# A change to a kernel

A Trainium2 kernel in raw Bass. Each change is traced through the code before it is run; then its result is given, and at the end why.

## The inputs

From the reference program:

~~~python
kernel_name = 'mk_seq_postln_d1_jaxref_r8_f9eae1'
_drawn_inputs = setup_inputs
def setup_inputs(seed: int=0):
    np.random.seed(seed)
    _w = jnp.asarray
    def _L0_attn_setup():
        import jax, jax.numpy as jnp
        import numpy as np
        import math
        B, S, HID = (2, 500, 128)
        H, W, STRIDE = (16, 64, 32)
        D = HID // H
        key = jax.random.key(seed)
        ks = jax.random.split(key, 10)
        std = 0.02
        inp = {'hidden_states': jax.random.normal(ks[0], (B, S, HID), dtype=jnp.float32), 'Wq': jax.random.normal(ks[1], (HID, HID), dtype=jnp.float32) * std, 'bq': jnp.zeros((HID,), dtype=jnp.float32), 'Wk': jax.random.normal(ks[2], (HID, HID), dtype=jnp.float32) * std, 'bk': jnp.zeros((HID,), dtype=jnp.float32), 'Wv': jax.random.normal(ks[3], (HID, HID), dtype=jnp.float32) * std, 'bv': jnp.zeros((HID,), dtype=jnp.float32), 'Wo': jax.random.normal(ks[4], (HID, HID), dtype=jnp.float32) * std, 'bo': jnp.zeros((HID,), dtype=jnp.float32), 'pos_bias': jax.random.normal(ks[5], (H, W, W), dtype=jnp.float32) * std}
        return inp
    _L0_attn_in = _L0_attn_setup()
    def _L0_ffn_setup():
        import jax, jax.numpy as jnp
        import numpy as np
        TOP_K = 2
        key = jax.random.key(seed)
        k0, k1, k2, k3, k4 = jax.random.split(key, 5)
        B, S, D, H, E = (4, 256, 128, 256, 8)
        x = jax.random.normal(k0, (B, S, D), dtype=jnp.float32)
        router_w = jax.random.normal(k1, (E, D), dtype=jnp.float32) * D ** (-0.5)
        w_gate = jax.random.normal(k2, (E, D, H), dtype=jnp.float32) * D ** (-0.5)
        w_up = jax.random.normal(k3, (E, D, H), dtype=jnp.float32) * D ** (-0.5)
        w_down = jax.random.normal(k4, (E, H, D), dtype=jnp.float32) * H ** (-0.5)
        return {'x': x, 'router_w': router_w, 'w_gate': w_gate, 'w_up': w_up, 'w_down': w_down}
    _L0_ffn_in = _L0_ffn_setup()
    _d = {'L0_attn_hidden_states': _L0_attn_in['hidden_states'], 'L0_attn_Wq': _L0_attn_in['Wq'], 'L0_attn_bq': _L0_attn_in['bq'], 'L0_attn_Wk': _L0_attn_in['Wk'], 'L0_attn_bk': _L0_attn_in['bk'], 'L0_attn_Wv': _L0_attn_in['Wv'], 'L0_attn_bv': _L0_attn_in['bv'], 'L0_attn_Wo': _L0_attn_in['Wo'], 'L0_attn_bo': _L0_attn_in['bo'], 'L0_attn_pos_bias': _L0_attn_in['pos_bias'], 'L0_ffn_router_w': _L0_ffn_in['router_w'], 'L0_ffn_w_gate': _L0_ffn_in['w_gate'], 'L0_ffn_w_up': _L0_ffn_in['w_up'], 'L0_ffn_w_down': _L0_ffn_in['w_down']}
    _x0 = _d['L0_attn_hidden_states']
    _d['L0_attn_hidden_states'] = jax.random.normal(jax.random.fold_in(jax.random.key(seed), 1), (32, 256, 128), dtype=_x0.dtype)
    del _x0
    return _d
def setup_inputs(seed=0):
    import zlib
    import numpy as np
    out = dict(_drawn_inputs(seed))
    spreads = {'L0_attn_bq': (0.0, 0.8),
     'L0_attn_bk': (0.0, 2.0),
     'L0_attn_bv': (0.0, 0.1),
     'L0_attn_bo': (0.0, 0.1)}
    factors = {'L0_attn_Wq': 7.716, 'L0_attn_Wk': 7.525, 'L0_attn_pos_bias': 26.638}
    for name, (base, spread) in spreads.items():
        noise = np.random.default_rng([zlib.crc32(name.encode()), seed]).standard_normal(out[name].shape)
        drawn = base * np.exp(spread * noise) if base else spread * noise
        out[name] = jnp.asarray(drawn.astype(out[name].dtype))
    for name, factor in factors.items():
        out[name] = (out[name] * factor).astype(out[name].dtype)
    return out
~~~

## The kernel

This version passes the check below. Parts that the changes do not touch are left out, as marked.

~~~python
from contextlib import ExitStack
import math
import concourse.bass as bass
from concourse import mybir
F32 = mybir.dt.float32
F32R = mybir.dt.float32r
F16 = mybir.dt.float16
BF16 = mybir.dt.bfloat16
U32 = mybir.dt.uint32
I32 = mybir.dt.int32
ALU = mybir.AluOpType
ACT = mybir.ActivationFunctionType
AX_X = mybir.AxisListType.X
P = 128
B, S, DM = 32, 256, 128
H, W, STRIDE = 16, 64, 32
D = DM // H
E, HID = 8, 256
WIDE = DM + E
EPS = 1e-5
EULER = 2.718281828459045
SCALE = 1.0 / float(D) ** 0.5
STEPS = B // 2
TOK = 2 * S
TT = TOK // P
CHUNKS = B * S // TOK
HALF = 256
HT = HALF // P
N_TOK = B * S
TOP = 2
ROW = DM + 2
PARTS = N_TOK // HALF
REGION = N_TOK + HALF
FULL = TOP * N_TOK // HALF
SPARE = E - 1
SLOT_CHUNKS = FULL + SPARE
KNOWN = STEPS - 4
# ... lines 38 to 49 stand in the diff
UNITS = [(0, 64), (128, 192), (256, 320), (384, 448), (32, 96), (160, 416), (288, 352)]
NU = len(UNITS)
SHARES = [(1.0, 0.5), (0.5, 0.5), (0.5, 1.0 / 3.0), (2.0 / 3.0, 1.0)]
TURNS = NU + 2
def share(first_token):
    w = (first_token % S) // STRIDE
    return 0 if w == 0 else 3 if w == 6 else 2 if w == 5 else 1
def place(j, g):
    return 8 * (j // 2) + 2 * g + j % 2
def build(nc, x, wq, bq, wk, bk, wv, bv, wo, bo, bias, bias_t, rw_t, wg, wu, wd, out):
    scratch = nc.dram_tensor("scratch", (2, 2, 4, C, D * G, TOK), F16, kind="Internal").ap()
    slots = nc.dram_tensor("slots", (E * REGION + SPARE * HALF, ROW), F32, kind="Internal").ap()
    results = nc.dram_tensor("results", (TOP * N_TOK + (E + SPARE) * HALF, DM), F32, kind="Internal").ap()
    results_steps = results[0:TOP * N_TOK, :].rearrange("(i p t c) d -> i p (t c d)", t=TT, p=P, c=TOP)
    x_steps = x.rearrange("b s d -> (b s) d").rearrange("(i t p) d -> i p t d", t=TT, p=P)
    out_steps = out.rearrange("b s d -> (b s) d").rearrange("(i p t) d -> i p (t d)", t=TT, p=P)
    with ExitStack() as ctx:
        def sb(name, shape, dt=F32):
            return ctx.enter_context(nc.sbuf_tensor(name, shape, dt))
        def sem(name):
            return ctx.enter_context(nc.semaphore(name))
        both = ctx.enter_context(nc.psum_tensor("both", [P, 2, 512], F32))
        bank = [both[:, i, :] for i in range(2)]
        quarter_ps = both[:, :, :].rearrange("p b (h c) -> p (b h) c", h=2)
        score_ps = ctx.enter_context(nc.psum_tensor("score_ps", [P, 2, 512], F32))
        scoret_ps = ctx.enter_context(nc.psum_tensor("scoret_ps", [P, 2, 512], F32))
        o_ps = ctx.enter_context(nc.psum_tensor("o_ps", [P, 512], F32))
        ctx_ps = ctx.enter_context(nc.psum_tensor("ctx_ps", [P, 512], F32))
# ... lines 78 to 84 left out
        w_v, w_o = (sb(n, [P, WIDE]) for n in ("w_v", "w_o"))
# ... lines 86 to 97 left out
        result_at = [sb(f"result_at{n}", [P, HT], U32) for n in range(RBUF)]
        expert_at, first_at = sb("expert_at", [P, SLOT_CHUNKS], I32), sb("first_at", [P, SLOT_CHUNKS], I32)
        attention = ExitStack()
        def sb(name, shape, dt=F32):
            return attention.enter_context(nc.sbuf_tensor(name, shape, dt))
# ... lines 103 to 125 left out
        mean_logit = sb("mean_logit", [P, TT, E])
        logit, top = sb("logit", [P, TT, E]), sb("top", [P, TT, E])
        top_at = sb("top_at", [P, TT, E], U32)
        top_f = sb("top_f", [P, TT, TOP])
        neg_top, expo, expo1 = (sb(n, [P, TOP * TT]) for n in ("neg_top", "expo", "expo1"))
        gate2 = sb("gate2", [P, TT, TOP])
        gsum, ginv = sb("gsum", [P, TT]), sb("ginv", [P, TT])
        pick = sb("pick", [P, TOP, TT, E])
        member = sb("member", [P, TT + 1, E], BF16)
        slot_of = sb("slot_of", [P, TT, E])
        picked = sb("picked", [P, TOP, TT, E])
        slot_f = sb("slot_f", [P, TOP * TT])
        def reuse(tile, taken_up, *shape):
            n = math.prod(shape)
            part = tile[:, taken_up[0]:taken_up[0] + n]
            taken_up[0] += n
            return part.rearrange("p (a b) -> p a b", b=shape[1]) if len(shape) == 2 else part
        products_in = ExitStack()
        blocks = products_in.enter_context(nc.sbuf_tensor("blocks", [P, 2, 2, G, 4, TOK], F16))
        stack = products_in.enter_context(nc.sbuf_tensor("stack", [P, 2, 2, G, TOK], F16))
        final_y = blocks[:, :, :, :, :, :].rearrange("p m n g j t -> p (m n g j t)").bitcast(F32).rearrange(
            "p (n t c d) -> p n t c d", t=TT, c=TOP, d=DM)
        products_in.close()
# ... lines 149 to 155 stand in the diff
        fill = sb("fill", [P, E, HT, ROW])
        early, wide, turned = [0], [0], [0]
        qk_free = qk_f[:, :, :].rearrange("p n t -> p (n t)")
        hl_free = qk_hl[:, :, :, :].rearrange("p n h t -> p (n h t)").bitcast(F32)
        xt_free = xt_sb[:, 0, :]
        region, marks, upto, number = (reuse(qk_free, early, *n) for n in ((E,), (E, PARTS), (E, E), (FIRST, E)))
        taken, full, cum, jump, ahead, rem, rise = (reuse(qk_free, early, E) for _ in range(7))
        first_of = reuse(qk_free, early, E + 1)
        over, at_most, summed = (reuse(hl_free, wide, *n) for n in ((E, PARTS), (E, E), (E, E)))
        past = reuse(hl_free, wide, FIRST, E)
        jumps = reuse(xt_free, turned, FIRST, E)
        first_f, expert_k = (reuse(xt_free, turned, FIRST) for _ in range(2))
        expert_f, expert_of, used, unused, spare_at, spare_of, at_f = (reuse(hl_free, wide, REST) for _ in range(7))
        rows_made = sem("rows_made")
        chain, neg_done, expo_done = sem("chain"), sem("neg_done"), sem("expo_done")
        wo_ps1, wo_turned, sums_made, r_ps, r_ready = sem("wo_ps1"), sem("wo_turned"), sem("sums_made"), sem("r_ps"), sem("r_ready")
        rank_ps, scattered = sem("rank_ps"), [sem(f"scattered{n}") for n in range(2)]
        qk_in, bqk_in, consts_in = sem("qk_in"), sem("bqk_in"), sem("consts_in")
        ident_made, v_cleared = sem("ident_made"), sem("v_cleared")
        bias_in = sem("bias_in")
        made = sem("made")
        first_constants = sem("first_constants")
# ... lines 178 to 197 left out
        ctx_done, ctxt_ready, wo_ps = sem("ctx_done"), sem("ctxt_ready"), sem("wo_ps")
        res_done, stats_done, mv_done = sem("res_done"), sem("stats_done"), sem("mv_done")
# ... lines 200 to 203 left out
        load_in, xt2_ps = [sem(f"load_in{n}") for n in range(XBUF)], sem("xt2_ps")
        x_high, x_low = sem("x_high"), sem("x_low")
        tables, table_at, filled, made_tables = sem("tables"), sem("table_at"), sem("filled"), sem("made_tables")
        fill_made, tables_begun = sem("fill_made"), sem("tables_begun")
        gate_ps, up_ps, silu_done, h_done = sem("gate_ps"), sem("up_ps"), sem("silu_done"), sem("h_done")
        y_ps, scaled, result_out = sem("y_ps"), sem("scaled"), [sem(f"result_out{n}") for n in range(RBUF)]
# ... lines 210 to 216 left out
        LINKS = 16
        def after(eng, semaphore, count):
            if not isinstance(count, int) or count > 0:
                eng.wait_ge(semaphore, count)
        def settle(eng):
            eng.nop(nofuse=True)
        def there(k):
            return not isinstance(k, int) or k < STEPS
        def all_steps(eng, step):
            for i in range(STEPS):
                step(i, i % 2, i == 0, i == STEPS - 1)
# ... lines 228 to 231 left out
            settle(eng)
        def store_half(eng, k, par, n, copies=range(C)):
            eng.wait_ge(halves, 4 * k + 2 * n + 2)
            eng.nop(nofuse=True)
            for c in copies:
                part = c % 2 if n == 0 else c // 2
                eng.dma_start(scratch[par, n, :, c, :, :].rearrange("j r t -> r j t"),
                              qk_hl[:, n, part, :]).then_inc(scratched, 16)
        def block_in(eng, par, n, j, signal):
            eng.dma_start(blocks[32 * j:32 * j + 32, par, 1 - n, :, j, :],
                          scratch[par, 1 - n, j].rearrange("c (d g) t -> (c d) g t", g=G)).then_inc(signal, 16)
        def routed(k):
            nc.gpsimd.wait_ge(chain, LINKS * (k + 1))
            settle(nc.gpsimd)
            nc.gpsimd.wait_ge(rows_made, k + 1)
            settle(nc.gpsimd)
        def scatter(k, n):
            nc.gpsimd.indirect_dma_start(slots, bass.IndirectOffsetOnAxis(ap=slot_at[:, k % 2, n:n + 1], axis=0),
                                         rows_sb[:, k % 2, n // TT, n % TT, :], None).then_inc(scattered[k % 2], 16)
        def ranks_ps(k):
            return bank[1 if there(k + 2) else 0][:, HALF:2 * HALF]
        def residual_ps(k):
# ... lines 254 to 266 stand in the diff
        total_sb = sb("total_sb", [P, 4, TT, DM])
        stats2, mv2 = sb("stats2", [P, 2, TT, 6]), sb("mv2", [P, 4, TT, 2])
        ve2, rstd2, shift2 = sb("ve2", [P, TT]), sb("rstd2", [P, 4, TT]), sb("shift2", [P, 4, TT])
        y_sb = sb("y_sb", [P, 4, TT, DM])
        with nc.Block() as block:
            @block.sync
            def _(sp):
                def load(k):
                    after(sp, xt_ps, k + 1 - XDEEP)
                    settle(sp)
                    after(sp, xb_ready, k + 1 - XDEEP)
                    settle(sp)
                    sp.dma_start(x_sb[:, k % XDEEP, :, :], x_steps[k]).then_inc(x_in[k % XDEEP], 16)
                load(0)
                for n, src in enumerate((wq, wk)):
                    sp.dma_start(qk_f[:, n, 0:P], src).then_inc(qk_in, 16)
                for dst, src in ((b_q, bq), (b_k, bk)):
                    sp.dma_start(dst[:, :], src.rearrange("(j r a) -> r j a", j=4, a=1),
                                 allow_slow_non_contiguous=True).then_inc(bqk_in, 16)
                for dst, src in ((w_v, wv), (w_o, wo)):
                    sp.dma_start(dst[:, 0:DM], src).then_inc(consts_in, 16)
                sp.dma_start(b_v[:, :], bv.rearrange("(p a) -> p a", a=1)).then_inc(consts_in, 16)
                sp.dma_start(b_o[:, :], bo.rearrange("(a d) -> a d", a=1).to_broadcast([P, DM])).then_inc(consts_in, 16)
                sp.dma_start(w_v[:, DM:WIDE], rw_t).then_inc(rw_in, 16)
# ... lines 291 to 355 left out
                def spare_fills():
                    sp.wait_ge(fill_made, 2)
                    settle(sp)
                    for n in range(SPARE):
                        at = E * REGION + n * HALF
                        sp.dma_start(slots[at:at + HALF, :].rearrange("(p t) c -> p t c", p=P),
                                     fill[:, n, :, :]).then_inc(filled, 16)
                def expert_fills():
# ... lines 364 to 366 left out
                    for e in range(E):
                        at = sp.value_load(fill_at[0:1, e:e + 1], min_val=REGION * e, max_val=REGION * e + N_TOK)
                        sp.dma_start(slots[bass.ds(at, HALF), :].rearrange("(p t) c -> p t c", p=P),
                                     fill[:, e, :, :]).then_inc(filled, 16)
                def slots_in(s):
                    after(sp, scaled, s + 1 - XBUF)
                    settle(sp)
                    at = table_value(sp, first_at, s, E * REGION + (SPARE - 1) * HALF)
                    sp.dma_start(xin[:, s % XBUF, :, :],
                                 slots[bass.ds(at, HALF), :].rearrange("(p t) c -> p t c", p=P)).then_inc(load_in[s % XBUF], 16)
                sp.wait_ge(st_ready, NU * (STEPS - 1))
# ... lines 378 to 380 left out
                for s in range(SLOT_CHUNKS):
                    if s == FIRST:
                        sp.wait_ge(filled, 16 * (SPARE + E))
                        for n in range(2):
                            sp.wait_ge(scattered[n], 16 * TOP * TT * STEPS // 2)
                        sp.wait_ge(tables, 2)
                    slots_in(s)
                    if s == XBUF:
# ... lines 389 to 400 left out
            def _(pool):
# ... lines 402 to 422 left out
                def add_bias(k, par):
                    pool.wait_ge(x_in[k % XDEEP], 16 * (k // XDEEP + 1))
                    after(pool, res_done, k - 1)
                    settle(pool)
                    pool.tensor_tensor(xb_sb[:, par, :, :], x_sb[:, k % XDEEP, :, :],
                                       b_o[:, :].unsqueeze(1).to_broadcast([P, TT, P]), ALU.add).then_inc(xb_ready, 1)
# ... lines 429 to 448 left out
                def table_constants():
                    pool.wait_ge(halves, 4 * STEPS)
# ... lines 451 to 453 left out
                    pool.iota(marks, pattern=[[0, E], [HALF, PARTS]], base=HALF, channel_multiplier=0,
# ... lines 455 to 459 left out
                def make_fill():
                    pool.wait_ge(st_ready, NU * (STEPS - 1))
# ... lines 462 to 464 left out
                    pool.iota(fill[:, :, :, DM + 1], pattern=[[HALF, E], [1, HT]], base=TOP * N_TOK + E * HALF,
                              channel_multiplier=HT, allow_small_or_imprecise_dtypes=True).then_inc(fill_made, 1)
                def results_out(s):
                    pool.wait_ge(scaled, s + 1)
                    settle(pool)
                    for t in range(HT):
# ... lines 471 to 475 left out
                def step(i, par, first, last):
# ... lines 477 to 503 left out
                    if i == STEPS - 3:
# ... lines 505 to 512 left out
                    elif i >= 2:
# ... lines 514 to 539 left out
                for n, shares in enumerate(SHARES):
                    for q in range(4):
                        link(pool.tensor_scalar(diag[32 * q:32 * q + 32, q // 2, n, :], fold_f[32 * q:32 * q + 32, 0:64],
                                                shares[q % 2], None, ALU.mult))
# ... lines 544 to 546 left out
                for s in range(SLOT_CHUNKS):
                    results_out(s)
                    if s == 0:
                        deviation(STEPS - 1)
                    if s == 4:
                        powers(STEPS - 1)
                    if 14 <= s < 14 + 2 * TOP * TT and s % 2 == 0:
                        if s == 14:
                            routed(STEPS - 1)
                        scatter(STEPS - 1, (s - 14) // 2)
# ... lines 557 to 572 left out
            def _(act):
# ... lines 574 to 577 left out
                def xt_copy(k, par):
                    act.wait_ge(xt_ps, k + 1)
                    after(act, v_ps, k - 1)
                    act.copy(xt_sb[:, par, :], bank[1][:, :]).then_inc(xt_ready, 1)
                def qk_copy(k):
                    for n, (b, s) in enumerate(((b_qs, SCALE), (b_k, 1.0))):
                        act.wait_ge(qk_ps, 2 * k + n + 1)
                        after(act, halves, 4 * k - 2 + 2 * n)
                        act.activation(qk_f[:, n, :], bank[n][:, :], ACT.Identity, bias=b[:, :], scale=s).then_inc(qk_copied, 1)
# ... lines 587 to 590 left out
                def v_copy(k, par, part):
                    if part == 0:
                        act.wait_ge(v_ps, k + 1)
                        after(act, pv_done, NU * (k - 1))
                        act.copy(x_logit[:, k % 2, :, :], quarter_ps[:, :, DM:WIDE])
                        for a in range(2):
                            values_of(par, slice(0, TT), 2 * a, a, 2 * a, slice(0, TT), 64)
                    elif part == 1:
# ... lines 599 to 605 left out
                def router_sums():
                    act.wait_ge(r_ps, 1)
                    act.copy(w_o[:, DM:WIDE], o_ps[:, 0:E])
                    act.copy(r_sums[:, :, :].rearrange("p a e -> p (a e)"), o_ps[:, E:3 * E]).then_inc(r_ready, 1)
                def norm(k, ts):
# ... lines 611 to 614 left out
                    for t in ts:
                        last = act.activation(rows_sb[:, k % 2, 0, t, 0:DM], res[:, t, :], ACT.Identity,
                                              bias=shift1[:, t:t + 1], scale=rstd[:, t:t + 1])
                    if ts[-1] == TT - 1:
                        last.then_inc(x1_done, 1)
                def ctx_copy(k):
                    act.wait_ge(ctx_done, NU * (k + 1))
                    after(act, wo_ps, k)
                    act.activation(ctxt_sb[:, :], ctx_ps[:, :], ACT.Identity, bias=b_v[:, :], scale=1.0).then_inc(ctxt_ready, 1)
# ... lines 624 to 640 left out
                            weights_high(i - 4)
                        if u == 5 and last:
                            act.wait_ge(w_low, E)
                            act.wait_ge(tables, 1)
                            weights_in(0, expert_of(0))
                    if there(i + 3):
                        xt_copy(i + 3, 1 - par)
                def weights_high(e):
                    if e == 0:
                        act.wait_ge(w_in, 48)
                    act.copy(wgu_sb[:, e, 0, :].bitcast(F32R), wgu_sb[:, e, 1, :]).then_inc(w_high, 1)
                def expert_of(s):
                    return table_value(act, expert_at, s, E - 1)
                def weights_in(s, e):
                    after(act, up_ps, s + 1 - WBUF)
                    settle(act)
                    act.copy(w_slot[:, s % WBUF, :, :], wgu_sb[:, e, :, :]).then_inc(w_ready, 1)
                def high(s):
                    act.wait_ge(xt2_ps, s + 1)
                    after(act, up_ps, s + 1 - HBUF)
                    settle(act)
                    act.copy(x_hi[:, s % HBUF, :], turned_ps(s)).then_inc(x_high, 1)
# ... lines 663 to 669 stand in the diff
                act.wait_ge(bqs_ready, 1)
                qk_copy(0)
                store_half(act, 0, 0, 1)
                xt_copy(1, 1)
                act.wait_ge(cleared, 1)
                act.wait_ge(scratched, 16 * 2 * C)
                act.nop(nofuse=True)
                for j in range(2, 4):
                    block_in(act, 0, 0, j, s_stacked)
                qk_copy(1)
                act.wait_ge(consts_in, 16 * N_CONST)
                act.wait_ge(v_cleared, 1)
                for part in range(3):
                    v_copy(0, 0, part)
                store_half(act, 1, 1, 1)
                act.wait_ge(wo_ps1, 1)
                act.copy(ctxt_sb[:, 0:P], o_ps[:, HALF:HALF + P]).then_inc(wo_turned, 1)
                router_sums()
                all_steps(act, step)
                high(0)
                ctx_copy(STEPS - 1)
                high(1)
                weights_in(1, expert_of(1))
                for s in range(SLOT_CHUNKS):
                    if s + 2 < SLOT_CHUNKS:
# ... lines 695 to 698 left out
                    if s + 2 < SLOT_CHUNKS:
                        high(s + 2)
                        weights_in(s + 2, e)
                    if s in (5, 6):
                        norm(STEPS - 1, (0, 1) if s == 5 else (2, 3))
                for n in range(RBUF):
                    act.wait_ge(result_out[n], 16 * HT * len(range(n, SLOT_CHUNKS, RBUF)))
# ... lines 706 to 709 left out
                for k in range(CHUNKS):
                    act.wait_ge(shift2_done, k + 1)
                    after(act, y_out[k % 4], 16 * (k // 4))
                    for t in range(TT if k < CHUNKS - 1 else 2):
                        last = act.activation(y_sb[:, k % 4, t, :], total_sb[:, k % 4, t, :], ACT.Identity,
                                              bias=shift2[:, k % 4, t:t + 1], scale=rstd2[:, k % 4, t:t + 1])
                    last.then_inc(y_done, 1)
            @block.vector
            def _(dve):
# ... lines 719 to 737 left out
                dve.tensor_scalar(ctxt_sb[:, P:2 * P], ctxt_sb[:, 2 * P:3 * P], b_oc[:, 0:1], None,
                                  ALU.mult).then_inc(sums_made, 1)
                clear(1)
                def maximum(k, par, v, ps=score_ps):
# ... lines 742 to 744 left out
                def max_copy(k):
                    dve.wait_ge(maxt_ps, k + 1)
                    after(dve, rows_in, 32 * k)
                    dve.tensor_copy(maxt_sb[:, :], bank[0][0:NU * H, 0:P]).then_inc(maxt_ready, 1)
                def normalise(i, par, u):
                    n = NU * i + u
                    dve.wait_ge(pv_done, n + 1)
                    o = o_ps[:, 0:144].rearrange("p (h a d) -> p h a d", h=8, a=2)
# ... lines 753 to 755 left out
                    dve.tensor_tensor(o_sb[:, (par + u) % 2, :, :, :].rearrange("p a h d -> p h a d"), o[:, :, :, 0:D],
                                      recip[:, :, :].unsqueeze(3).to_broadcast([P, 8, 2, D]), ALU.mult).then_inc(norm_done, 1)
                def residual(k, par):
# ... lines 759 to 761 left out
                    for ps, t0, t1 in residual_ps(k):
                        dve.tensor_tensor(sum_logit[:, t0:t1, :], ps[:, :, DM:WIDE], x_logit[:, par, t0:t1, :], ALU.add)
                        last = dve.tensor_tensor(res[:, t0:t1, :], ps[:, :, 0:DM], xb_sb[:, par, t0:t1, :], ALU.add)
                    last.then_inc(res_done, 1)
                def deviations(k):
                    dve.wait_ge(res_done, k + 1)
# ... lines 768 to 775 left out
                def shift_x1(k):
# ... lines 777 to 779 left out
                    dve.scalar_tensor_tensor(out=shift1[:, :], in0=mean_var[:, :, 0], scalar=-1.0, in1=rstd[:, :],
                                             op0=ALU.mult, op1=ALU.mult).then_inc(shift1_done, 1)
# ... lines 782 to 785 left out
                def link(ins, k, n):
                    ins.then_inc(chain, 1)
                    dve.wait_ge(chain, LINKS * k + n)
                    settle(dve)
                def top_a(k):
# ... lines 791 to 793 left out
                    dve.tensor_tensor(mean_logit[:, :, :], mean_var[:, :, 0:1].to_broadcast([P, TT, E]),
                                      r_sums[:, 0:1, :].to_broadcast([P, TT, E]), ALU.mult)
# ... lines 796 to 801 left out
                def top_b(k):
                    dve.scalar_tensor_tensor(out=neg_top[:, :].rearrange("p (t c) -> p t c", t=TT), in0=top[:, :, 0:TOP],
                                             scalar=-1.0, in1=rstd[:, :].unsqueeze(2).to_broadcast([P, TT, TOP]),
                                             op0=ALU.mult, op1=ALU.mult).then_inc(neg_done, 1)
# ... lines 806 to 809 left out
                    for c in range(TOP):
                        last = dve.tensor_tensor(pick[:, c, :, :], lane[:, :].unsqueeze(1).to_broadcast([P, TT, E]),
# ... lines 812 to 814 left out
                def gates(k):
# ... lines 816 to 824 left out
                    last = dve.scalar_tensor_tensor(out=rows_sb[:, k % 2, :, :, DM],
                                                    in0=gate2[:, :, :].rearrange("p t c -> p c t"), scalar=float(TOP),
                                                    in1=ginv[:, :].unsqueeze(1).to_broadcast([P, TOP, TT]),
                                                    op0=ALU.mult, op1=ALU.mult)
# ... lines 829 to 832 left out
                def places(k, par):
# ... lines 834 to 836 left out
                    dve.tensor_tensor(slot_of[:, :, :], ranks[:, 0:TT, :],
                                      counts[:, 1 - par, :].unsqueeze(1).to_broadcast([P, TT, E]), ALU.add)
                    link(dve.tensor_tensor(counts[:, par, :], ranks[:, TT, :], counts[:, 1 - par, :], ALU.add), k, 13)
                    for c in range(TOP):
                        last = dve.tensor_tensor(picked[:, c, :, :], pick[:, c, :, :], slot_of[:, :, :], ALU.mult)
# ... lines 842 to 903 left out
                def count_known(par):
                    dve.wait_ge(table_at, 4)
                    dve.wait_ge(scratched, 16 * 2 * C * STEPS)
                    dve.wait_ge(v_ps, STEPS - 1)
# ... lines 908 to 910 left out
                    tied(dve.tensor_tensor(over, taken.unsqueeze(2).to_broadcast([P, E, PARTS]), marks, ALU.is_ge))
                    tied(dve.tensor_reduce(full, over, AX_X, ALU.add))
                    tied(dve.tensor_tensor(summed, at_most, full.unsqueeze(1).to_broadcast([P, E, E]), ALU.mult))
                    tied(dve.tensor_reduce(cum, summed, AX_X, ALU.add))
                    tied(dve.tensor_scalar(jump, full, -float(HALF), float(REGION), ALU.mult, ALU.add))
                def place_known_a():
                    tied(dve.tensor_tensor(past, number, cum.unsqueeze(1).to_broadcast([P, FIRST, E]), ALU.is_ge))
                    tied(dve.tensor_reduce(expert_k, past, AX_X, ALU.add))
                def place_known_b():
                    tied(dve.tensor_copy(expert_at[:, 0:FIRST], expert_k))
                    tied(dve.tensor_tensor(jumps, past, jump.unsqueeze(1).to_broadcast([P, FIRST, E]), ALU.mult))
                    tied(dve.tensor_reduce(first_f, jumps, AX_X, ALU.add))
                    dve.scalar_tensor_tensor(out=first_at[:, 0:FIRST], in0=number[:, :, 0], scalar=float(HALF), in1=first_f,
                                             op0=ALU.mult, op1=ALU.add).then_inc(tables, 1)
                def count_rest(par):
                    dve.tensor_copy(fill_at[:, :], counts[:, par, :]).then_inc(tables_begun, 1)
                    tied(dve.scalar_tensor_tensor(out=taken, in0=counts[:, par, :], scalar=float(HALF - 1), in1=region,
                                                  op0=ALU.add, op1=ALU.subtract))
                    tied(dve.tensor_tensor(over, taken.unsqueeze(2).to_broadcast([P, E, PARTS]), marks, ALU.is_ge))
                def fill_experts():
                    dve.wait_ge(filled, 16 * SPARE)
                    settle(dve)
                    dve.tensor_scalar(fill[:, :, :, DM + 1], fill[:, :, :, DM + 1], -float(E * HALF), None,
# ... lines 934 to 944 left out
                def sum_left():
                    tied(dve.tensor_scalar(jump, rise, -float(HALF), float(REGION), ALU.mult, ALU.add))
                    tied(dve.tensor_tensor(summed, at_most, rem.unsqueeze(1).to_broadcast([P, E, E]), ALU.mult))
                    tied(dve.tensor_reduce(cum, summed, AX_X, ALU.add))
                def place_rest_a():
                    tied(dve.tensor_tensor(past[:, 0:REST, :], number[:, 0:REST, :],
                                           cum.unsqueeze(1).to_broadcast([P, REST, E]), ALU.is_ge))
                    tied(dve.tensor_reduce(expert_f, past[:, 0:REST, :], AX_X, ALU.add))
                def place_rest_b():
                    tied(dve.tensor_tensor(jumps[:, 0:REST, :], past[:, 0:REST, :],
                                           jump.unsqueeze(1).to_broadcast([P, REST, E]), ALU.mult))
                    tied(dve.tensor_reduce(first_f[:, 0:REST], jumps[:, 0:REST, :], AX_X, ALU.add))
                def place_rest_c():
                    tied(dve.tensor_scalar(at_f, number[:, 0:REST, 0], first_of[:, 0:1], float(HALF), ALU.add, ALU.mult))
                    tied(dve.tensor_tensor(at_f, at_f, first_f[:, 0:REST], ALU.add))
                    tied(dve.tensor_scalar(used, expert_f, float(E), None, ALU.is_lt))
                def place_spare():
                    tied(dve.tensor_tensor(expert_at[:, FIRST:SLOT_CHUNKS], expert_f, used, ALU.mult))
                    tied(dve.tensor_scalar(spare_at, number[:, 0:REST, 0], float(HALF),
                                           float(E * REGION - (FULL - FIRST) * HALF), ALU.mult, ALU.add))
                    tied(dve.tensor_scalar(unused, used, -1.0, 1.0, ALU.mult, ALU.add))
                def place_last():
                    tied(dve.tensor_tensor(at_f, at_f, used, ALU.mult))
                    tied(dve.tensor_tensor(spare_of, spare_at, unused, ALU.mult))
                    dve.tensor_tensor(first_at[:, FIRST:SLOT_CHUNKS], at_f, spare_of, ALU.add).then_inc(tables, 1)
                def low(s):
                    dve.wait_ge(x_high, s + 1)
                    after(dve, up_ps, s + 1 - HBUF)
                    settle(dve)
                    dve.tensor_tensor(x_lo[:, s % HBUF, :], turned_ps(s), x_hi[:, s % HBUF, :].bitcast(F32),
                                      ALU.subtract).then_inc(x_low, 1)
                def hidden(s):
                    dve.wait_ge(silu_done, s + 1)
# ... lines 978 to 989 stand in the diff
                                                        scalar=xin[:, s % XBUF, t, DM:DM + 1], in1=xin[:, s % XBUF, t, 0:DM],
                                                        op0=ALU.mult, op1=ALU.add)
                    last.then_inc(scaled, 1)
                for v in range(NU):
                    maximum(0, 0, v, (score_ps, scoret_ps)[v % 2])
                max_copy(0)
                all_steps(dve, step)
                low(0)
                low(1)
                for s in range(SLOT_CHUNKS):
                    if s >= LATE:
                        scale(s - LATE)
                    hidden(s)
                    if s + 2 < SLOT_CHUNKS:
                        low(s + 2)
                    if s == 0:
                        residual(STEPS - 1, 1)
                        deviations(STEPS - 1)
                    if s == 4:
                        shift_x1(STEPS - 1)
                    if s == 8:
                        second_rows(STEPS - 1)
                    if s == 7:
                        top_a(STEPS - 1)
                        top_b(STEPS - 1)
                    if s == 10:
                        gates(STEPS - 1)
                    if s == 11:
                        places(STEPS - 1, 1)
                    if s == 13:
                        count_rest((STEPS - 1) % 2)
                    if s == 14:
                        count_done()
                    if s == 15:
                        count_left()
                    if s == 16:
                        sum_left()
                    if s == 17:
                        place_rest_a()
                    if s == 18:
                        place_rest_b()
# ... lines 1031 to 1038 left out
                for s in range(SLOT_CHUNKS - LATE, SLOT_CHUNKS):
                    scale(s)
# ... lines 1041 to 1045 left out
                def shift(k):
                    dve.wait_ge(rstd2_done, k + 1)
                    after(dve, y_done, k - 3)
                    dve.scalar_tensor_tensor(out=shift2[:, k % 4, :], in0=mv2[:, k % 4, :, 0], scalar=-1.0,
                                             in1=rstd2[:, k % 4, :], op0=ALU.mult, op1=ALU.mult).then_inc(shift2_done, 1)
# ... lines 1051 to 1074 left out
                for t in range(2, TT):
                    last = dve.tensor_scalar(y_sb[:, k % 4, t, :], total_sb[:, k % 4, t, :], mv2[:, k % 4, t, 0:1],
                                             rstd2[:, k % 4, t:t + 1], ALU.subtract, ALU.mult)
                last.then_inc(last_rows, 1)
            @block.tensor
            def _(pe):
                pe.wait_ge(ident_made, 1)
                def turn_x(k, par):
# ... lines 1083 to 1085 left out
                    elif k >= 2:
                        pe.wait_ge(v_copied, k - 1)
                        after(pe, chain, LINKS * (k - 4) + 13)
                    for t in range(TT):
                        last = pe.transpose(bank[1][:, t * P:(t + 1) * P], x_sb[:, k % XDEEP, t, :], ident[:, :])
                    last.then_inc(xt_ps, 1)
                def project_qk(k, par):
# ... lines 1093 to 1096 left out
                    for n, w in enumerate((w_q, w_k)):
                        if k == 0:
                            pe.wait_ge(w_turned, n + 1)
                        pe.matmul(bank[n][:, :], w[:, :], xt_sb[:, par, :], start=True, stop=True).then_inc(qk_ps, 1)
                def router_products():
# ... lines 1102 to 1104 left out
                    for n, part in enumerate((0, 2, 1)):
                        last = pe.matmul(o_ps[:, n * E:(n + 1) * E], ctxt_sb[:, part * P:(part + 1) * P], w_v[:, DM:WIDE],
                                         start=True, stop=True)
                    last.then_inc(r_ps, 1)
                def ranks(k):
                    pe.wait_ge(chain, LINKS * k + 7)
                    pe.wait_ge(res_done, k + 1)
# ... lines 1112 to 1120 left out
                def project_v(k, par):
                    if k >= 2:
                        pe.wait_ge(res_done, k - 1)
                    else:
                        pe.wait_ge(qk_copied, 2 * (k + 2))
                    for t in range(TT):
                        last = pe.matmul(quarter_ps[:, t, 0:WIDE], xt_sb[:, par, t * P:(t + 1) * P], w_v[:, :],
# ... lines 1128 to 1140 left out
                def bias_s(k, v, ps=score_ps, behind=0):
# ... lines 1142 to 1152 left out
                def scores(k, par, v, ps=score_ps):
# ... lines 1154 to 1167 left out
                def values(i, par, u):
# ... lines 1169 to 1173 left out
                    if u < 3:
                        for pair in range(H // 2):
                            cols = slice(18 * pair, 18 * pair + 18)
                            for quarter in range(4):
                                rows = slice(32 * quarter, 32 * quarter + 32)
                                h, q0 = 2 * pair + quarter // 2, 32 * (quarter % 2)
                                last = pe.matmul(o_ps[rows, cols], prob[:, (par + u) % 2, h * W + q0:h * W + q0 + 32],
                                                 v_sb[:, par, u, h, :, :].rearrange("p a d -> p (a d)"), start=True, stop=True)
                    else:
                        for h in range(H):
                            rows = slice(64 * (h % 2), 64 * (h % 2) + 64)
                            cols = slice(18 * (h // 2), 18 * (h // 2) + 18)
                            last = pe.matmul(o_ps[rows, cols], prob[:, (par + u) % 2, h * W:(h + 1) * W],
                                             v_sb[:, par, u, h, :, :].rearrange("p a d -> p (a d)"), start=True, stop=True)
                    last.then_inc(pv_done, 1)
                def context(i, par, u):
# ... lines 1190 to 1193 left out
                    for a in range(2):
                        t0 = UNITS[u][a]
                        for e in range(2):
                            rows = slice(64 * e, 64 * e + 64)
                            last = pe.matmul(ctx_ps[rows, t0:t0 + W],
# ... lines 1199 to 1202 left out
                def project_out(k):
# ... lines 1204 to 1206 left out
                    after(pe, chain, LINKS * (k - 1) + 13)
# ... lines 1208 to 1215 left out
                def turn_maxima(k, par):
                    pe.wait_ge(max_done, NU * (k + 1))
                    pe.wait_ge(v_copied, k + 1)
                    pe.transpose(bank[0][0:NU * H, 0:P], neg_max[:, par, :, :, :].rearrange("p n u h -> p (n u h)"),
                                 ident[:, :]).then_inc(maxt_ps, 1)
                def step(i, par, first, last):
                    for u in range(TURNS):
# ... lines 1223 to 1233 left out
                        if u == 0:
                            if first:
                                turn_x(2, 0)
                            elif last:
                                project_out(i - 1)
                            elif there(i + 2):
# ... lines 1240 to 1246 left out
                                bias_t(i + 1, 0)
                            if there(i + 3):
                                turn_x(i + 3, 1 - par)
                        if u == NU and last:
                            turn(0)
                        if first and u == 2:
                            pe.wait_ge(constants, 1)
                        if u >= 2:
                            context(i, par, u - 2)
                        if last and u == 4:
                            ranks(i - 1)
                        if 1 <= u <= NU:
                            values(i, par, u - 1)
                        if u == 1 and first:
                            project_qk(2, 0)
                        if u == 1 and not (first or last):
                            project_out(i - 1)
                        if u == 2 and there(i + 1):
                            project_v(i + 1, 1 - par)
                        if u == 5 and not (first or last):
                            ranks(i - 1)
                def turn(s):
# ... lines 1269 to 1292 stand in the diff
                        last.then_inc(signal, 1)
# ... lines 1294 to 1302 stand in the diff
                            last = pe.matmul(y[:, cols], h_sb[:, s % HBUF, c, cols], wd_sb[:, e, c, :],
                                             start=(c == 0), stop=(c == 1))
                    last.then_inc(y_ps, 1)
                for k in range(2):
                    turn_x(k, k)
                    project_qk(k, k)
                pe.wait_ge(first_constants, 1)
                pe.wait_ge(consts_in, 16 * N_CONST)
                pe.wait_ge(rw_in, 16)
                project_v(0, 0)
                pe.transpose(o_ps[:, HALF:HALF + P], w_o[:, 0:DM], ident[:, :]).then_inc(wo_ps1, 1)
                pe.wait_ge(dve_made, 2)
                for v in range(NU):
                    bias_s(0, v, (score_ps, scoret_ps)[v % 2], 1)
                    scores(0, 0, v, (score_ps, scoret_ps)[v % 2])
                turn_maxima(0, 0)
                router_products()
# ... lines 1320 to 1330 stand in the diff
                    if s == 10:
# ... lines 1332 to 1339 stand in the diff
    import concourse.bacc as bacc
    from concourse import mybir as mb
    from concourse.bass_utils import run_bass_kernel_spmd
    a = {n.replace("L0_attn_", "").replace("L0_ffn_", ""): np.asarray(v) for n, v in inputs.items()}
    qk = np.array([8 * (4 * g + j) + d for j in range(4) for d in range(D) for g in range(G)])
    order = np.empty(H, int)
    for j in range(4):
        for g in range(G):
            order[place(j, g)] = 4 * g + j
    vals = np.array([8 * h + d for h in order for d in range(D)])
    turned = np.array([8 * h + d for h in np.concatenate([order[0::2], order[1::2]]) for d in range(D)])
    bias = a["pos_bias"][order]
    arrays = {
        "x": a["hidden_states"], "wq": a["Wq"][:, qk], "bq": a["bq"][qk], "wk": a["Wk"][:, qk], "bk": a["bk"][qk],
        "wv": a["Wv"][:, vals], "bv": a["bv"][turned], "wo": a["Wo"][turned], "bo": a["bo"],
        "bias": bias.transpose(1, 0, 2).reshape(W, H * W), "bias_t": bias.transpose(2, 0, 1).reshape(W, H * W),
        "rw_t": a["router_w"].T, "wg": a["w_gate"], "wu": a["w_up"], "wd": a["w_down"],
    }
    nc = bacc.Bacc("TRN2", target_bir_lowering=False, num_devices=1)
    feeds, args = {}, []
    for name, v in arrays.items():
        v = np.ascontiguousarray(v)
        feeds[f"in_{name}"] = v
# ... lines 1363 to 1367 left out
~~~

## The check

Each version is built for the chip and then run in the instruction-level simulator with its race detector on. The run must end, and the outputs must be finite and agree with the reference within bounds. A version can fail by a data race, a semaphore race, a deadlock, NaN or inf, wrong values, a read of memory that it has not written, or a refusal by the build. The simulator fills memory that was never written with NaN and refuses most reads of bytes that still belong to an earlier tile.

## Change 1, to the kernel above

~~~diff
--- before.py
+++ after.py
@@ -38,12 +38,13 @@
 FIRST = ((KNOWN + 1) * TOP * TOK - E * (HALF - 1) + HALF - 1) // HALF
 REST = SLOT_CHUNKS - FIRST
 AHEAD = CHUNKS
-XBUF = 8
+XBUF = 11
 XDEEP = 3
 HBUF = 4
 RBUF = 8
 WBUF = 3
-LATE = 2
+LATE = 3
+THIRD = 12
 G = 4
 C = 4
 BY_POOL = (4, 7, 10, 13)
@@ -149,7 +150,7 @@
         w_slot = sb("w_slot", [P, WBUF, 2, 2 * HID], F32R)
         x_hi, x_lo = sb("x_hi", [P, HBUF, HALF], F32R), sb("x_lo", [P, HBUF, HALF], F32R)
         xin = sb("xin", [P, XBUF, HT, ROW])
-        sb("to_blocks_1", [P, 992])
+        sb("to_blocks_1", [P, 212])
         h_sb = sb("h_sb", [P, HBUF, 2, HALF])
         scaled_sb = sb("scaled_sb", [P, RBUF, HT, DM])
         silu_sb = sb("silu_sb", [P, 2, 2 * HALF])
@@ -254,13 +255,19 @@
             if there(k + 1):
                 return [(quarter_ps[:, :, 0:WIDE], 0, TT)]
             return [(bank[0][:, 0:3 * WIDE].rearrange("p (t c) -> p t c", c=WIDE), 0, 3),
-                    (o_ps[:, HALF:HALF + WIDE].unsqueeze(1), 3, TT)]
+                    (bank[1][:, HALF:HALF + WIDE].unsqueeze(1), 3, TT)]
         def table_value(eng, table, s, largest):
             return eng.value_load(table[0:1, s:s + 1], min_val=0, max_val=largest)
         def turned_scores(i, u):
             return scoret_ps if there(i + 1) or u % 2 == 0 else score_ps
         def turned_ps(s):
-            return bank[1 if s < 2 * HT * HBUF or s % 2 else 0][:, 0:HALF]
+            return bank[1][:, 0:HALF] if s < 2 else ctx_ps[:, (s % 2) * HALF:(s % 2) * HALF + HALF]
+        def gate_up_ps(s):
+            return (score_ps, scoret_ps)[s % 2] if s < THIRD else (both, score_ps, scoret_ps)[(s - THIRD) % 3]
+        def same_banks(s):
+            return s - 2 if s < THIRD else s - 3 if s > THIRD else -1
+        def y_ps_of(s):
+            return o_ps[:, (s % 2) * HALF:(s % 2) * HALF + HALF]
         attention.close()
         def sb(name, shape, dt=F32):
             return ctx.enter_context(nc.sbuf_tensor(name, shape, dt))
@@ -663,7 +670,7 @@
                 def silu(s):
                     act.wait_ge(gate_ps, s + 1)
                     after(act, h_done, s - 1)
-                    act.activation(silu_sb[:, s % 2, :], (score_ps, scoret_ps)[s % 2][:, 0, :], ACT.Silu).then_inc(silu_done, 1)
+                    act.activation(silu_sb[:, s % 2, :], gate_up_ps(s)[:, 0, :], ACT.Silu).then_inc(silu_done, 1)
                 xt_copy(0, 0)
                 act.wait_ge(bqk_in, 32)
                 act.mul(b_qs[:, :], b_q[:, :], SCALE).then_inc(bqs_ready, 1)
@@ -978,12 +985,12 @@
                     dve.wait_ge(up_ps, s + 1)
                     after(dve, y_ps, s + 1 - HBUF)
                     dve.tensor_tensor(h_sb[:, s % HBUF, :, :].rearrange("p c t -> p (c t)"), silu_sb[:, s % 2, :],
-                                      (score_ps, scoret_ps)[s % 2][:, 1, :], ALU.mult).then_inc(h_done, 1)
+                                      gate_up_ps(s)[:, 1, :], ALU.mult).then_inc(h_done, 1)
                 def scale(s):
                     dve.wait_ge(y_ps, s + 1)
                     after(dve, result_out[s % RBUF], 16 * HT * (s // RBUF))
                     settle(dve)
-                    y = (o_ps, ctx_ps)[s % 2]
+                    y = y_ps_of(s)
                     dve.tensor_copy(result_at[s % RBUF][:, :], xin[:, s % XBUF, :, DM + 1])
                     for t in range(HT):
                         last = dve.scalar_tensor_tensor(out=scaled_sb[:, s % RBUF, t, :], in0=y[:, t * P:(t + 1) * P],
@@ -1269,24 +1276,24 @@
                     pe.wait_ge(load_in[s % XBUF], 16 * (s // XBUF + 1))
                     if s == 0:
                         pe.wait_ge(res_done, STEPS - 1)
-                    if s < 2 * HT * HBUF:
-                        after(pe, x_low, s)
-                    elif s == 2 * HT * HBUF:
-                        pe.wait_ge(chain, LINKS * (STEPS - 1) + 13)
-                    else:
+                    elif s == 1:
+                        pe.wait_ge(x_low, 1)
+                    elif s >= 4:
                         pe.wait_ge(x_low, s - 1)
                     for q in range(HT):
                         last = pe.transpose(turned_ps(s)[:, q * P:(q + 1) * P], xin[:, s % XBUF, q, 0:DM], ident[:, :])
                     last.then_inc(xt2_ps, 1)
                 def gate_up(s):
-                    after(pe, h_done, s - 1)
+                    after(pe, h_done, same_banks(s) + 1)
+                    if s == THIRD:
+                        pe.wait_ge(chain, LINKS * (STEPS - 1) + 13)
                     pe.wait_ge(x_low, s + 1)
                     pe.wait_ge(w_ready, s + 1)
                     b, w = s % HBUF, s % WBUF
                     for n, signal in ((0, gate_ps), (1, up_ps)):
                         for hh in range(2):
                             cols = slice(n * HID + hh * P, n * HID + hh * P + P)
-                            out_ps = (score_ps, scoret_ps)[s % 2][:, n, hh * HALF:(hh + 1) * HALF]
+                            out_ps = gate_up_ps(s)[:, n, hh * HALF:(hh + 1) * HALF]
                             pe.matmul(out_ps, w_slot[:, w, 0, cols], x_lo[:, b, :], start=True, stop=False)
                             pe.matmul(out_ps, w_slot[:, w, 1, cols], x_hi[:, b, :], start=False, stop=False)
                             last = pe.matmul(out_ps, w_slot[:, w, 0, cols], x_hi[:, b, :], start=False, stop=True)
@@ -1294,9 +1301,7 @@
                 def down(s, e):
                     pe.wait_ge(h_done, s + 1)
                     after(pe, scaled, s - 1)
-                    if s == 0:
-                        pe.wait_ge(res_done, STEPS)
-                    y = (o_ps, ctx_ps)[s % 2]
+                    y = y_ps_of(s)
                     for t in range(HT):
                         cols = slice(t * P, (t + 1) * P)
                         for c in range(2):
@@ -1320,11 +1325,11 @@
                 all_steps(pe, step)
                 turn(1)
                 pe.wait_ge(tables, 1)
-                e_of = None
+                e_before = e_of = None
                 for s in range(SLOT_CHUNKS):
                     if s == FIRST:
                         pe.wait_ge(tables, 2)
-                    e_before, e_of = e_of, table_value(pe, expert_at, s, E - 1)
+                    e_two, e_before, e_of = e_before, e_of, table_value(pe, expert_at, s, E - 1)
                     gate_up(s)
                     if s == 0:
                         project_out(STEPS - 1)
@@ -1332,8 +1337,9 @@
                         ranks(STEPS - 1)
                     if s + 2 < SLOT_CHUNKS:
                         turn(s + 2)
-                    if s:
-                        down(s - 1, e_before)
+                    if s >= 2:
+                        down(s - 2, e_two)
+                down(SLOT_CHUNKS - 2, e_before)
                 down(SLOT_CHUNKS - 1, e_of)
 def kernel(**inputs):
     import numpy as np
~~~

### Trace

1. Hunks, in order.
 - Constants: XBUF 8→11, LATE 2→3, THIRD=12.
 - Pad `to_blocks_1` 992→212 floats.
 - `residual_ps`, final step: the fourth quarter moves from `o_ps[:, 256:392]` to `bank[1][:, 256:392]`.
 - `turned_ps`: `bank[1][:, 0:256]` for s<2, then alternating halves of `ctx_ps`.
 - New `gate_up_ps` (adds `both` from s=12), `same_banks`, and `y_ps_of` (halves of `o_ps`).
 - `silu`, `hidden` and `scale` read through these names.
 - `turn` and `gate_up` get new waits; `down` loses `res_done, STEPS`.
 - PE loop: `down` runs two chunks late, with `e_two` and a two-call tail.

2. Space. Does `xin` grow into live bytes? Per partition, `w_slot` is 3·2·512·4=12288, `x_hi`+`x_lo` 8192, `xin` 11·2·130·4=11440, pad 848. The total is 32768; before it was 12288+8192+8320+3968=32768. One `par` of `blocks` is 2·4·4·512·2=32768 bytes. The extra `xin` slots overlay par 0; step 15 uses par 1, and loads follow `sp.wait_ge(st_ready, NU * (STEPS - 1))`=105, past step 14. The sum matches to the byte.

3. `xin` rotation. STEPS=16, SLOT_CHUNKS=64+7=71, FIRST=11527//256=45. `slots_in(11)` waits `scaled` 1, `slots_in(70)` waits 60: the previous owner of slot 70%11 is chunk 59, whose scale makes 60. `turn` waits `load_in[s % XBUF]` at 16·(s//11+1). Correct. What the body of `if s == XBUF` issues is left out; it now runs after `slots_in(11)`, which needs only `scale(0)`, at DVE trip 3.

4. `gate_up` banks. Is each reuse waited for? s=2: wait `h_done` 1 (chunk 0). s=11: wait 10 (chunk 9). s=12: `both`, no `h_done` wait, but `chain` 16·15+13. s=13: `score_ps`, last held by 10, wait 11. s=14: `scoret_ps`, last held by 11, wait 12. s=15: `both`, wait 13. s=70: index 58%3=1, `score_ps`, previous 67, wait 68. `hidden` waits for `silu_done` first, so `h_done` covers both readers. At s=12 link 13 follows both reads of `ranks` in `places`, in trip 11 on DVE. That trip needs `gate_up(11)`, `turn(13)` and `down(8)`, all issued earlier on PE. No cycle.

5. `down` bookkeeping. At s=2 `e_two` is chunk 0's expert; at s=70 it is chunk 68's. After the loop `e_before` is 69's and `e_of` 70's. DVE trip s does `scale(s-3)`, needing `down(s-3)` from PE trip s-1. `down(s)` waits `scaled` s-1, that is `scale(s-2)`, from DVE trip s+1; PE issues that `down` in trip s+2. Hidden's `h_sb` wait, `y_ps` s-3, is met by `down(s-4)` in PE trip s-2. No deadlock. The down groups are closed one after the other, so clearing `has_written` over the bank loses no partial sum.

6. `turn` starts. `turn(1)` waits `x_low` 1, so `bank[1][:, 0:256]` has been read by `high(0)` and `low(0)`. `turn(2)` has no wait of its own on `ctx_ps`; it is issued after `project_out(STEPS - 1)`, which consumes `ctxt_sb` from `ctx_copy`. The head of `project_out`, where that wait would stand, is left out. Byte reuse later: `turn(4)` waits `x_low` 3, so chunk 2's half is free. In bytes, the halves are safe.

7. Bytes are not the unit for PSUM, however. The Trainium skill's PSUM page says two engines on the same bank × quadrant at once collide, disjoint columns and reads against reads included, and that the guard must be by bank. `ctx_ps` is [P, 512] F32, 2048 bytes: exactly one bank. Its two halves therefore share a bank, as do those of `o_ps`.

8. Can PE write one half while a reader is in the other? Middle trip, s=20 on PE: `gate_up(20)` waits `x_low` 21, then `turn(22)` waits `x_low` 21, so low(20) is done. Chunk 21 was turned in trip 19 into `ctx_ps[:, 256:512]`. `high(21)` on ACT waits only `xt2_ps` 22 among the turn's signals, and `low(21)` follows `x_high` 22. `turn(22)` writes `ctx_ps[:, 0:256]`. No wait makes it follow `high(21)` or `low(21)`: `x_low` 22 is asked for only by `gate_up(21)`, after `turn(22)` on the queue. `down(18)` follows the turn. So a PE write and an ACT or DVE read of all four quadrants of one bank are unordered. The first such pair is `turn(3)` in trip 1 against `high(2)`/`low(2)`: `turn(3)` has no `x_low` wait, and `gate_up(1)` demands only 2.

9. Readers against each other: once `turn(22)` lands, `high(22)` on ACT may run while `low(21)` reads on DVE. `high(22)` waits `xt2_ps` 23 and `up_ps` 19; neither implies `low(21)`. This is a second unordered pair on the bank.

10. `o_ps`: `down(5)` writes `[:, 256:512]` after `scaled` 4, so `scale(4)` may still be reading `[:, 0:256]`. Same bank, unordered. The old pair `(o_ps, ctx_ps)` alternated banks under this same wait.

11. `project_out(15)` now writes `bank[1][:, 256:392]`. Before it PE asked for `x_low` 1 only, in `gate_up(0)`, among printed lines. `high(1)` comes after `ctx_copy` on ACT and reads `bank[1][:, 0:256]`; `low(1)` too. The left-out lines of `project_out` cannot be checked for a further wait; none of them is in the diff. This is a probable fourth pair, met earliest.

12. Did the earlier code rely on bytes only? The removed lines point the other way: `down(0)` waited `res_done` STEPS though y used `o_ps[:, 0:256]` and the residual 256:392; `turn(16)` waited `chain` 13 though `ranks_ps` lay in `bank[0][:, 256:512]`. Both waits separated disjoint columns of one bank. The diff removes that protection.

13. Weighing. Values, space, counts and expert registers come out consistent; no deadlock or stale read appears. The remaining fault is bank sharing between engines without an order, in `bank[1]`, `ctx_ps` and `o_ps`, on every chunk. The expected failure is a PSUM bank conflict reported as a data race, first around `project_out(15)` or `turn(3)`. The doubt is whether the check orders accesses by bank or only by bytes; by bytes alone the version would run through.

Verdict before the run: it fails with a data race (chance of passing: 36 in 100).

### Result

The version failed with a data race.

~~~text
PsumBankConflict: PSUM bank conflict (core 0): PE WRITE(both) and the earlier Activation READ(both) both use PSUM bank 1, partitions 0-31, and nothing orders them: the earlier instruction is Activation instruction #407 and engine PE is only synchronized with Activation instructions through #406.
Prior Instruction I-4760 : ACT TensorCopy out=[dt.float32r@x_hi_set+256:[[1024, 128], [1, 256]]] in=[dt.float32@both_set+512:[[1024, 128], [1, 256]]]  update:S[x_high]++1
Current Instruction I-19304 :  PE Matmult out=[dt.float32@both_set+768:[[1024, 128], [1, 136]]] in=[dt.float32@w_o_set:[[136, 128], [1, 136]], dt.float32@ctxt_sb_set+384:[[512, 128], [1, 128]]] start_tensor_calc=True stop_tensor_calc=True tile_size=(128, 128) tile_position=(0, 0)  update:S[wo_ps]++1
  Fi
~~~

## Trying a fix

Step 11 found it: PE's `both_set+768` write is `project_out(STEPS - 1)` in `bank[1]`; Activation #407 reads `both_set+512` into `x_hi_set+256`, which is `high(1)`. The message's tail is cut. Steps 8 to 10 name the same slip in `ctx_ps` and `o_ps`; all need whole-bank waits.

~~~diff
--- before.py
+++ after.py
@@ -1277,8 +1277,6 @@
                     if s == 0:
                         pe.wait_ge(res_done, STEPS - 1)
-                    elif s == 1:
-                        pe.wait_ge(x_low, 1)
-                    elif s >= 4:
-                        pe.wait_ge(x_low, s - 1)
+                    else:
+                        pe.wait_ge(x_low, s)
                     for q in range(HT):
                         last = pe.transpose(turned_ps(s)[:, q * P:(q + 1) * P], xin[:, s % XBUF, q, 0:DM], ident[:, :])
@@ -1301,5 +1299,5 @@
                 def down(s, e):
                     pe.wait_ge(h_done, s + 1)
-                    after(pe, scaled, s - 1)
+                    after(pe, scaled, s)
                     y = y_ps_of(s)
                     for t in range(HT):
@@ -1333,4 +1331,5 @@
                     gate_up(s)
                     if s == 0:
+                        pe.wait_ge(x_low, 2)
                         project_out(STEPS - 1)
                     if s == 10:
~~~

`x_low` 2 puts both reads of chunk 1 before `project_out`. `turn(s)` then follows `low(s - 1)`, and `down(s)` follows `scale(s - 1)`. The new risk is a cycle: `down(s)` on PE trip s+2 needs the head of DVE trip s+2, whose `down(s - 1)` and `turn(s + 3)` stand earlier on PE. `low(1)` precedes the DVE loop. Space is unchanged. A fault in left-out lines remains possible, but a pass is likely. Chance of passing: 86 in 100.

The patched version passed the check.

The pass confirms that the three edits together leave no race or deadlock in the simulator; none was tested alone, and the patched version was not run on a chip. The patch cures the fault with real order. It gives up overlap of `turn(s)` with the reads of chunk s-1, and of `down(s)` with `scale(s - 1)`. The fourth quarter could also return to `o_ps`, with `down(0)` waiting again for `res_done`; that was not run, and it would order only the reported pair, not those inside `ctx_ps` and `o_ps`.

## Why change 1 failed

The rule that decides the case is the one in the Trainium skill's PSUM page: two engines may not use one bank and quadrant unordered, whatever the columns. Before the change the fourth quarter lay in `o_ps`, apart from the turned chunks, and `down(0)` waited for `res_done`.

By that page a TensorE write overlapping a ScalarE read raises `PSUM_COLLISION` and the reader mostly gets wrong data, so results on a chip may be wrong when the two overlap (not run).

The trace in hindsight. The forecast was right. Step 11 names the pair, resting on step 7's bank rule; its doubt about the left-out head of `project_out` is settled by the message.

Step 8 is false in "asked for only by `gate_up(21)`": `turn(23)` also waits `x_low` 22, though later on the queue. Step 12 is false in "The diff removes that protection" for the chain wait, which moves into `gate_up` at `THIRD`; only the `res_done` wait of `down(0)` goes. Step 11 places the wait for `x_low` 1 in `gate_up(0)` alone, but `turn(1)` asks for it too, as step 6 says; the count is the same. Step 13 is false in "on every chunk" for `bank[1]`, which holds turned chunks only for s<2 and whose pair is met once.

Step 9 leans on the partly left-out ACT loop. No run reported the pairs of steps 8, 9 and 10, since the first message came earlier. The patched version orders them: `turn(s)` waits for `x_low` s and `down(s)` for `scaled` s.

To carry over. When a change moves a PSUM result into the free columns of a bank that another engine still reads, find the wait that orders the write against every access by another engine to that bank in the same quadrants, not merely to those columns.
